# A change to a kernel

A Trainium2 kernel in raw Bass. Each change is traced through the code before it is run; then its result is given, and at the end why.

## The inputs

From the reference program:

~~~python
kernel_name = 'mk_vit_tower_d1_tok_img768_r4_b9e3fd'
~~~

The reference program's inputs, by name, type and shape:

~~~text
x: float32 [32, 3, 96, 96]
L0_tok_ln1_g: float32 [768]
L0_tok_ln1_b: float32 [768]
L0_tok_W: float32 [768, 192]
L0_tok_b: float32 [192]
L0_tok_ln2_g: float32 [192]
L0_tok_ln2_b: float32 [192]
L0_attn_in_proj_weight: float32 [576, 192]
L0_attn_in_proj_bias: float32 [576]
L0_attn_logit_scale: float32 [12, 1, 1]
L0_attn_head_scale: float32 [12, 1, 1]
L0_attn_out_w: float32 [192, 192]
L0_attn_out_b: float32 [192]
L0_ffn_w_in: float32 [1024, 192]
L0_ffn_g_in: float32 [192]
L0_ffn_w_out: float32 [192, 512]
L0_ffn_g_out: float32 [512]
~~~

## The kernel

This version passes the check below. Parts that the changes do not touch are left out, as marked.

~~~python
from contextlib import ExitStack
import concourse.bass as bass
from concourse import mybir
ALU = mybir.AluOpType
ACT = mybir.ActivationFunctionType
AX = mybir.AxisListType
F32 = mybir.dt.float32
BF16 = mybir.dt.bfloat16
I16 = mybir.dt.int16
I32 = mybir.dt.int32
P = 128
B, C, IMG = 32, 3, 96
PS = 16
G = IMG // PS
NPATCH = G * G
FEAT = C * PS * PS
KF = FEAT // P
D = 192
HC = D // 2
DR = D - P
H, DH = 12, 16
HP = H // 2
FF = 512
KH = FF // P
T = B * NPATCH // P
WHOLE = 4
WT = G // 2
LN_EPS, RMS_EPS, Q_EPS = 1e-5, 1e-6, 1e-5
NORM_EPS = 1e-12
QMAX = 127.0
LOGIT_MAX = 4.605170185988092
ROUND = 12582912.0
LOW = 16384.0
NORM_EPS4 = LN_EPS * RMS_EPS / (1.0 + RMS_EPS)
QUANT_GAIN = QMAX / Q_EPS / (1.0 + RMS_EPS) ** 0.5
Y_GAIN = Q_EPS / (QMAX * FF ** 0.5)
E5_GAIN = RMS_EPS * (Q_EPS / QMAX) ** 2 / 4.0
RSQRT_BITS = 1596981248.0
RSQRT_POLY = (-4.800725989352685, 9.406197882972911, -9.746409741798763, 6.813401626909552)
NORM_SCALE = 7.142061302335728
VAR_ON_DVE = tuple(range(T))
XH_ON_DVE = (0, 1, 2)
XH_ON_ACT = (3, 4, 5, 6, 7, 8)
COPIED_ON_DVE = (1, 2)
COPIED_ON_ACT = (3, 4, 5, 6, 7, 8)
WEIGHED_ON_DVE = (8,)
WEIGHED_ON_POOL = (0, 1, 2, 3, 4, 5, 6, 7)
UP_COPIED = (0, 1, 2, 3)
UP_READ = (4, 5, 6, 7, 8)
def vit_layer(nc, x, ln1_g, ln1_b, w_emb, b_emb, ln2_g, ln2_b, w_in_proj, b_in_proj, logit_scale,
              head_scale, w_out_proj, b_out_proj, w_ff_in, g_in, w_ff_out, g_out, out):
    ctx = ExitStack()
    with ctx:
        def sb(name, shape, dt=F32):
            return ctx.enter_context(nc.sbuf_tensor(name, shape, dt))
        def sem(name):
            return ctx.enter_context(nc.semaphore(name))
        bank = [ctx.enter_context(nc.psum_tensor(f"bank{k}", [P, 512], F32)) for k in range(8)]
# ... lines 59 to 87 left out
        wo_t = sb("wo_t", [P, KH, D], BF16)
# ... lines 89 to 93 left out
        ident_b = sb("ident_b", [P, P], BF16)
# ... lines 95 to 97 left out
        mround = sb("mround", [P, 2])
# ... lines 99 to 144 left out
        f_h = sb("f_h", [P, T, 1])
        e5 = sb("e5", [P, T, 1])
        th = sb("th", [P, 2, FF])
        yg = sb("yg", [P, 2, FF])
# ... lines 149 to 152 left out
        yw = sb("yw", [P, 3, FF])
# ... lines 154 to 158 left out
        qs5 = sb("qs5", [P, T, 1])
        yq = sb("yq", [P, 2, FF])
        yqT = sb("yqT", [P, 3, FF], BF16)
# ... lines 162 to 181 left out
                "p_bias_mm p_col p_wc p_bst p_mv p_biasc p_tab p_qkvT p_qkvE p_ls p_lse p_lsd p_hs p_oT p_oE "
                "p_abs_i p_abs_o p_sum p_mean p_inv p_wo1 p_wi1 p_wo2 p_wi2 p_woT p_woE p_wiT p_wiE p_fac "
                "xp0_ok xp_ok xpd_ok bst1_ok mv1_ok rs1_ok xTl_ps xTh_ps xTl_ok xTh_ok h0_ps h0s_ok ms2_ok "
                "rs2_ok hg_ok h_ok bst3_ok mv3_ok rs3_ok nm3_ok xh_ok xhd_ok xhT_ps xhT_ok qkv_ps sq_ok vx_ok "
                "ss_ok ssm_ok ng_ok nw_ok nv_ok np0_ok np1_ok np2_ok np3_ok qkn_ok qT_ok kT_ok s_ps mx_ok "
                "sm_ok pr_ok pT_ok o_ps rsum_ok on_ok oT_ps oT_ok a_ps h2_ok bst4_ok mv4_ok s4_ok p_gsc xc_ok "
                "ax4_ok ri4_ok qs4_ok an4_ok f_h_ok e5_ok xq_ok xqT_ps xqT_ok ff_ps th_ok yg_ok up_ok yyp_ok "
                "yy_ok ysq_ok yw_ok ywd_ok ms5_ok s5_ok ax5_ok ri5_ok qs5_ok an5_ok f2_ok yq_ok yqT_ps yqT_ok "
                "o2_ps out_ok").split())
        def qk_slots(s):
            return qkp[:, s, :, :, :, :].rearrange("p c a e d -> p (c a) e d")[:, :, 0:4:3, :]
        def q_slots(s):
            return qkp[:, s, 0, :, :, :][:, :, 0:4:3, :]
        w_v = yy[:, :, :].rearrange("p s f -> p (s f)")[:, 0:KF * D].rearrange("p (k d) -> p k d", d=D)
        abs_out = yw[:, :, :].rearrange("p s f -> p (s f)")
        def low_half(rows):
            return rows.bitcast(I16)[:, 0::2].bitcast(BF16)
        xT_lo, xT_hi = bank[0][:, :], bank[1][:, 0:FEAT - 512]
        yqT_bank = bank[0].bitcast(BF16)[:, 0:FF]
        yqT_bits = bank[0].bitcast(I16)[:, 0:FF]
        small_bank = bank[1][:, 0:2 * P].rearrange("p (c t) -> p c t", c=2)
        gate_ps, up_ps = bank[2], bank[3]
        xqT_bank = bank[3].bitcast(BF16)[:, 0:2 * P].rearrange("p (c t) -> p c t", c=2)
        xqT_bits = bank[3].bitcast(I16)[:, 0:2 * P].rearrange("p (c t) -> p c t", c=2)
        qk_ps = bank[4][:, 0:2 * D]
        sum_ps = bank[3][:, 0:2]
        v_ps = bank[5][:, 0:D]
        o_bank = bank[5][:, 0:H * (DH + 1)].rearrange("p (h d) -> p h d", h=H)
        sc_ps = bank[6][:, 0:H * B].rearrange("p (h m) -> p h m", h=H)
        mean_bank = bank[6][:, 0:D]
        bias_ps = bank[5][:, 0:D]
        emb_bank = bank[7][:, 0:D]
        proj_bank = bank[6][:, 0:D]
        last_bank = bank[7][:, 0:D]
        spare_bank = bank[7][:, 3 * P:4 * P]
        def wait_all(eng, freed):
            for done, count in freed:
                eng.wait_ge(done, count)
        def x_tile(t):
            return xs[:, t // WT, :, :, PS * (t % WT):PS * (t % WT) + PS]
        def x_flat(t):
            return xp[:, t % 3].rearrange("p c r w -> p (c r w)")
        def x_rows(t):
            return x_tile(t).rearrange("p c r w -> p (c r) w")
        def x_half(t, n):
            return x_rows(t)[:, 24 * n:24 * (n + 1), :]
        def load_emb(eng, s):
            eng.dma_start(w_emb_sb[:, C * s:C * (s + 1), :].rearrange("p c d -> p (c d)"),
                          w_emb[C * P * s:C * P * (s + 1), :].rearrange("(p c) d -> p (c d)", c=C)).then_inc(ld_emb, 16)
        def load_column(eng, dst, src, done):
            eng.dma_start(dst[:, :].rearrange("p (s c) -> p s c", s=2),
                          src.rearrange("(s p c) -> p s c", s=2, c=C)).then_inc(done, 16)
        def load_half_rows(eng, g, c, js, done):
            for j in js:
                h, half = (j, g) if g < 2 else (WHOLE + j % 2, j // 2)
                eng.dma_start(xs[32 * j:32 * j + 32, g, c, :, :],
                              x[:, c, PS * h:PS * (h + 1), PS * WT * half:PS * WT * (half + 1)]).then_inc(done, 16)
        def store(eng, t, js):
            eng.wait_ge(out_ok, t + 1)
            for j in js:
                patch = G * j + t if t < G else G * (WHOLE + j % 2) + WT * (j // 2) + t - G
                eng.dma_start(out[:, patch, :], h2_all[32 * j:32 * j + 32, t, :]).then_inc(stored, 16)
# ... lines 244 to 272 left out
        def _(pool):
            def c_id_set():
                pool.wait_ge(z_id, 1)
                nc.gpsimd.affine_select(out=ident[:, :], in_=ident[:, :], compare_op=ALU.not_equal, fill=1.0,
                                        base=0, pattern=[[-1, P]], channel_multiplier=1).then_inc(c_id, 1)
            def z_id_set():
                nc.gpsimd.memset(ident[:, :], 0.0).then_inc(z_id, 1)
            def c_ones_set():
                nc.gpsimd.memset(ones[:, :], 1.0).then_inc(c_ones, 1)
            def c_round_set():
                nc.gpsimd.memset(mround[:, 0:1], -LOW).then_inc(c_round, 1)
                nc.gpsimd.memset(mround[:, 1:2], ROUND + LOW).then_inc(c_round, 1)
            def c_div_set():
                nc.gpsimd.memset(ls_div[:, 1, :], 1.0).then_inc(c_div, 1)
            def c_vx_set():
                nc.gpsimd.memset(vx[:, :, :, DH:DH + 1], 1.0).then_inc(c_vx, 1)
            def c_pad_set():
                nc.gpsimd.memset(qkp[:, :, :, :, :, :], 0.0).then_inc(c_pad, 1)
            def c_eps_set():
                nc.gpsimd.memset(bst1[:, :, 12:14], 0.0).then_inc(c_eps, 1)
                nc.gpsimd.memset(bst1[:, :, 14:15], FEAT * LN_EPS).then_inc(c_eps, 1)
                nc.gpsimd.memset(bst3[:, :, 6:8], 0.0).then_inc(c_eps, 1)
                nc.gpsimd.memset(bst3[:, :, 8:9], D * LN_EPS).then_inc(c_eps, 1)
                nc.gpsimd.memset(bst4[:, :, 6:8], 0.0).then_inc(c_eps, 1)
                nc.gpsimd.memset(bst4[:, :, 8:9], D * NORM_EPS4).then_inc(c_eps, 1)
                nc.gpsimd.memset(h0s[:, :, D:D + 1], (D * LN_EPS) ** 0.5).then_inc(c_eps, 1)
            def c_half_set():
                nc.gpsimd.memset(mhalf[:, :], -0.5).then_inc(c_half, 1)
                nc.gpsimd.memset(mfour[:, :], -4.0).then_inc(c_half, 1)
            def c_idb_set():
                pool.wait_ge(c_id, 1)
                nc.gpsimd.tensor_copy(ident_b[:, :], ident[:, :]).then_inc(c_idb, 1)
            def lsd_():
                pool.wait_ge(p_lse, 1)
                pool.wait_ge(c_div, 1)
                nc.gpsimd.tensor_scalar(ls_div[:, :, :], ls_div[:, :, :], NORM_SCALE, None, ALU.mult).then_inc(p_lsd, 1)
            def whs_():
                pool.wait_ge(ld_o, 48)
                for r in range(2):
                    w = w_o_raw[:, r, :].rearrange("p (h d) -> p h d", h=H)
                    nc.gpsimd.tensor_tensor(out=w, in0=w, in1=hs_bc[0:HC, :].unsqueeze(2).to_broadcast([HC, H, DH]), op=ALU.mult).then_inc(p_hs, 1)
            def wfac_():
                pool.wait_ge(p_mean, 2)
                nc.gpsimd.tensor_scalar(wfac[:, 0:1], wmean[:, 0:1], 0.5 * Q_EPS / QMAX ** 2, None, ALU.mult).then_inc(p_fac, 1)
                nc.gpsimd.tensor_scalar(wfac[:, 1:2], wmean[:, 1:2], Q_EPS / QMAX ** 2, None, ALU.mult).then_inc(p_fac, 1)
            def rs1_(t):
                if t == 0:
                    pool.wait_ge(c_half, 2)
                pool.wait_ge(mv1_ok, t + 1)
                nc.gpsimd.tensor_tensor(out=rs1[:, t, :], in0=mv1[:, t, 1:2], in1=mhalf[:, :], op=ALU.pow).then_inc(rs1_ok, 1)
            def rs2_(t):
                pool.wait_ge(ms2_ok, t + 1)
                nc.gpsimd.tensor_tensor(out=rs2[:, t, :], in0=ms2[:, t, :], in1=mhalf[:, :], op=ALU.pow).then_inc(rs2_ok, 1)
            def hg_(t):
                if t == 0:
                    pool.wait_ge(ld_ln2, 32)
                pool.wait_ge(h0s_ok, t + 1)
                nc.gpsimd.tensor_tensor(out=hg[:, t % 3, :], in0=h0s[:, t % 3, 0:D], in1=g2_bc[:, :], op=ALU.mult).then_inc(hg_ok, 1)
            def rs3_(t):
                pool.wait_ge(mv3_ok, t + 1)
                nc.gpsimd.tensor_tensor(out=rs3[:, t, :], in0=mv3[:, t, 1:2], in1=mhalf[:, :], op=ALU.pow).then_inc(rs3_ok, 1)
            def nm3_(t):
                pool.wait_ge(rs3_ok, t + 1)
                nc.gpsimd.tensor_scalar(nm3[:, t, :], mv3[:, t, 0:1], rs3[:, t, :], -1.0, ALU.mult, ALU.mult).then_inc(nm3_ok, 1)
            def nw_(t):
                pool.wait_ge(ng_ok, t + 1)
                nc.gpsimd.tensor_tensor(out=rw[:, t, :], in0=ssm[:, t, :], in1=ry[:, t, :], op=ALU.mult).then_inc(nw_ok, 1)
            def nv_(t):
                pool.wait_ge(nw_ok, t + 1)
                nc.gpsimd.tensor_tensor(out=rv[:, t, :], in0=rw[:, t, :], in1=ry[:, t, :], op=ALU.mult).then_inc(nv_ok, 1)
            def s4_(t):
                pool.wait_ge(mv4_ok, t + 1)
                nc.gpsimd.tensor_tensor(out=s4[:, t, :], in0=mv4[:, t, 1:2], in1=mhalf[:, :], op=ALU.pow).then_inc(s4_ok, 1)
            def gsc_():
                pool.wait_ge(ld_gin, 16)
                nc.gpsimd.tensor_scalar(gin_s[:, :], gin_bc[:, :], QUANT_GAIN, 1.0, ALU.mult, ALU.mult).then_inc(p_gsc, 1)
            def an4_(t):
                pool.wait_ge(ax4_ok, t + 1)
                pool.wait_ge(s4_ok, t + 1)
                nc.gpsimd.tensor_scalar(an4[:, t, :], ax4[:, t, :], s4[:, t, :], QMAX, ALU.mult, ALU.max).then_inc(an4_ok, 1)
            def f_h_(t):
                if t == 0:
                    pool.wait_ge(p_fac, 2)
                pool.wait_ge(an4_ok, t + 1)
                nc.gpsimd.tensor_scalar(f_h[:, t, :], an4[:, t, :], wfac[:, 0:1], None, ALU.mult).then_inc(f_h_ok, 1)
            def e5_(t):
                if t == 0:
                    pool.wait_ge(c_half, 2)
                pool.wait_ge(f_h_ok, t + 1)
                nc.gpsimd.tensor_tensor(out=e5[:, t, :], in0=f_h[:, t, :], in1=mfour[:, :], op=ALU.pow).then_inc(e5_ok, 1)
            def yyp(t):
                pool.wait_ge(yg_ok, t + 1)
                n = UP_COPIED.index(t)
                pool.wait_ge(up_ok, n + 1)
                nc.gpsimd.tensor_tensor(out=yy[:, t % 3, :], in0=yg[:, t % 2, :], in1=ups[:, n % 2, :], op=ALU.mult).then_inc(yyp_ok, 1)
# ... lines 368 to 377 left out
            def ms5_(t):
                pool.wait_ge(ysq_ok, t + 1)
                pool.wait_ge(e5_ok, t + 1)
                nc.gpsimd.tensor_scalar(ms5[:, t, :], e5[:, t, :], E5_GAIN, ssy[:, t, :], ALU.mult, ALU.add).then_inc(ms5_ok, 1)
            def s5_(t):
                pool.wait_ge(ms5_ok, t + 1)
                nc.gpsimd.tensor_tensor(out=s5[:, t, :], in0=ms5[:, t, :], in1=mhalf[:, :], op=ALU.pow).then_inc(s5_ok, 1)
            def an5_(t):
                pool.wait_ge(ax5_ok, t + 1)
                pool.wait_ge(s5_ok, t + 1)
                nc.gpsimd.tensor_scalar(an5[:, t, :], ax5[:, t, :], s5[:, t, :], QMAX, ALU.mult, ALU.max).then_inc(an5_ok, 1)
            def f2_(t):
                pool.wait_ge(an5_ok, t + 1)
                nc.gpsimd.tensor_scalar(f2[:, t, :], an5[:, t, :], wfac[:, 1:2], None, ALU.mult).then_inc(f2_ok, 1)
# ... lines 392 to 405 left out
        def _(act):
# ... lines 407 to 412 left out
            def tab_():
                act.wait_ge(c_round, 2)
                nc.scalar.activation(warm_act[:, :], mround[:, 0:1], ACT.Copy).then_inc(p_tab, 1)
            def qkvE_():
                act.wait_ge(p_qkvT, 1)
                for b in range(3):
                    nc.scalar.activation(w_qkv[0:HC, :, :].rearrange("p c n -> p (c n)")[:, 4 * HC * b:4 * HC * (b + 1)],
                                         bank[4 + b][0:HC, 0:4 * HC], ACT.Copy).then_inc(p_qkvE, 1)
            def lse_():
                act.wait_ge(p_ls, 1)
                nc.scalar.activation(ls_div[:, 0, :], ls_min[:, :], ACT.Exp, scale=-2.0).then_inc(p_lse, 1)
            def woEp_():
                act.wait_ge(p_oT, 1)
                nc.scalar.activation(w_o[0:HC, :, :].rearrange("p c n -> p (c n)"), bank[6][0:HC, 0:2 * D], ACT.Copy).then_inc(p_oE, 1)
            def absi_():
                act.wait_ge(ld_wi, 16)
                nc.scalar.activation(abs_out.rearrange("p (k d) -> p k d", d=D), wi_raw[:, :, :], ACT.Abs, accum_out=wabs[:, 0:1]).then_inc(p_abs_i, 1)
            def abso_():
                act.wait_ge(ld_wo, 16)
                act.wait_ge(p_abs_i, 1)
                nc.scalar.activation(abs_out[0:HC, 0:2 * FF], wo_raw[:, :, :].rearrange("p k d -> p (k d)"), ACT.Abs,
                                         accum_out=wabs[0:HC, 1:2]).then_inc(p_abs_o, 1)
            def wo1_():
                act.wait_ge(p_inv, 1)
                act.wait_ge(c_round, 2)
                nc.scalar.activation(wo_raw[:, :, :], wo_raw[:, :, :], ACT.Identity, bias=mround[0:HC, 1:2], scale=winv[0:HC, 1:2]).then_inc(p_wo1, 1)
            def wi1_():
                act.wait_ge(p_inv, 1)
                act.wait_ge(c_round, 2)
                nc.scalar.activation(wi_raw[:, :, :], wi_raw[:, :, :], ACT.Identity, bias=mround[:, 1:2], scale=winv[:, 0:1]).then_inc(p_wi1, 1)
            def woE_():
                act.wait_ge(p_woT, 1)
                act.wait_ge(c_round, 2)
                nc.scalar.activation(wo_t[:, :, :].rearrange("p k d -> p (k d)"), bank[2].bitcast(I16)[:, 0:KH * D], ACT.Identity,
                                     bias=mround[:, 0:1]).then_inc(p_woE, 1)
            def wiE_():
                act.wait_ge(p_wiT, 1)
                nc.scalar.activation(wi_t[:, 0:2 * FF], bank[2].bitcast(I16)[:, :], ACT.Identity, bias=mround[:, 0:1]).then_inc(p_wiE, 1)
                nc.scalar.activation(wi_t[:, 2 * FF:3 * FF], bank[3].bitcast(I16)[:, 0:FF], ACT.Identity, bias=mround[:, 0:1]).then_inc(p_wiE, 1)
            def xp0(c):
                act.wait_ge(ld_x[c], 16 * 4)
                nc.scalar.activation(xp[:, 0, c, :, :], x_tile(0)[:, c], ACT.Copy).then_inc(xp0_ok, 1)
            def xp_(t):
                if t >= WT:
                    act.wait_ge(ld_xg[t // WT - 1], 16 * 4 * C)
                nc.scalar.activation(xp[:, t % 3, :, :, :], x_tile(t), ACT.Copy).then_inc(xp_ok, 1)
            def xTel(t):
                act.wait_ge(xTl_ps, t + 1)
                nc.scalar.activation(xT[:, t % 3, 0:512], xT_lo, ACT.Copy).then_inc(xTl_ok, 1)
            def xTeh(t):
                act.wait_ge(xTh_ps, t + 1)
                nc.scalar.activation(xT[:, t % 3, 512:FEAT], xT_hi, ACT.Copy).then_inc(xTh_ok, 1)
            def ms2_(t, *freed):
                if t == 0:
                    act.wait_ge(c_eps, 7)
                act.wait_ge(h0s_ok, t + 1)
                wait_all(act, freed)
                nc.scalar.activation(sqj[:, :], h0s[:, t % 3, :], ACT.Square, scale=D ** -0.5, accum_out=ms2[:, t, :]).then_inc(ms2_ok, 1)
            def xh_(t):
                act.wait_ge(nm3_ok, XH_ON_ACT.index(t) + 1)
                nc.scalar.activation(xh[:, t % 3, :], h_all[:, t, :], ACT.Identity, bias=nm3[:, t, :], scale=rs3[:, t, :]).then_inc(xh_ok, 1)
            def xhTe(t):
                act.wait_ge(xhT_ps, t + 1)
                nc.scalar.activation(xhT[0:HC, t % 3, :, :], small_bank[0:HC, :, :], ACT.Copy).then_inc(xhT_ok, 1)
            def sq_(t):
                act.wait_ge(qkv_ps, t + 1)
                nc.scalar.activation(sq[:, t % 2, :], qk_ps, ACT.Square).then_inc(sq_ok, 1)
            def vx_(t):
                if t == 0:
                    act.wait_ge(c_vx, 1)
                act.wait_ge(qkv_ps, t + 1)
                nc.scalar.activation(vx[:, t, :, 0:DH], v_ps.rearrange("p (h d) -> p h d", h=H), ACT.Copy).then_inc(vx_ok, 1)
            def pr_(t):
                act.wait_ge(sm_ok, t + 1)
                nc.scalar.activation(pr[:, t % 3, :, :], sm[:, t % 2, :, :], ACT.Exp).then_inc(pr_ok, 1)
            def oTe(t):
                act.wait_ge(oT_ps, t + 1)
                nc.scalar.activation(oT[0:HC, t % 3, :, :], small_bank[0:HC, :, :], ACT.Copy).then_inc(oT_ok, 1)
            def xq_(t):
                if t == 0:
                    act.wait_ge(c_round, 2)
                act.wait_ge(qs4_ok, t + 1)
                nc.scalar.activation(xq[:, t % 3, :], xc[:, t % 3, :], ACT.Identity, bias=mround[:, 1:2], scale=qs4[:, t, :]).then_inc(xq_ok, 1)
            def xqTe(t):
                act.wait_ge(xqT_ps, t + 1)
                nc.scalar.activation(xqT[:, t % 3, :, :], xqT_bits, ACT.Identity, bias=mround[:, 0:1]).then_inc(xqT_ok, 1)
            def th_(t):
                act.wait_ge(ff_ps, t + 1)
                act.wait_ge(f_h_ok, t + 1)
                nc.scalar.activation(th[:, t % 2, :], gate_ps[:, :], ACT.Tanh, scale=f_h[:, t, :]).then_inc(th_ok, 1)
            def upc(t):
                act.wait_ge(ff_ps, t + 1)
                nc.scalar.activation(ups[:, UP_COPIED.index(t) % 2, :], up_ps[:, :], ACT.Copy).then_inc(up_ok, 1)
            def ysq_(t, *freed):
                if t in UP_COPIED:
                    act.wait_ge(yyp_ok, UP_COPIED.index(t) + 1)
                else:
                    act.wait_ge(yy_ok, UP_READ.index(t) + 1)
                wait_all(act, freed)
                nc.scalar.activation(junk[:, :], yy[:, t % 3, :], ACT.Square, scale=Y_GAIN, accum_out=ssy[:, t, :]).then_inc(ysq_ok, 1)
            def yq_(t):
                act.wait_ge(qs5_ok, t + 1)
                nc.scalar.activation(yq[:, t % 2, :], yw[:, t % 3, :], ACT.Identity, bias=mround[:, 1:2], scale=qs5[:, t, :]).then_inc(yq_ok, 1)
            def yqTe(t):
                act.wait_ge(yqT_ps, t + 1)
                nc.scalar.activation(yqT[:, t % 3, :], yqT_bits, ACT.Identity, bias=mround[:, 0:1]).then_inc(yqT_ok, 1)
            xp0(1); xp0(0); xp0(2); xTel(0); xTeh(0); xTel(1); xTeh(1); ms2_(0); xTel(2); xTeh(2); ms2_(1); qkvE_()
            xhTe(0); lse_(); xp_(3); xp_(4); sq_(0); xTel(3); xTeh(3); xhTe(1); xTel(4); xp_(5); vx_(0); ms2_(2); xTel(5)
            ms2_(3, (ms2_ok, 3)); xTeh(4); xTeh(5); sq_(1); woEp_(); xp_(6); vx_(1); xp_(7); xp_(8); xTel(6); xh_(3)
            xhTe(2); absi_(); ms2_(4); pr_(0); vx_(2); xTeh(6); sq_(2); ms2_(5, (ms2_ok, 5)); abso_(); xhTe(3); oTe(0)
            ms2_(6); xTeh(7); pr_(1); xh_(4); xTel(7); vx_(3); sq_(3); pr_(2); xhTe(4); wo1_(); oTe(1); ms2_(7); wi1_()
            xTel(8); xTeh(8); sq_(4); pr_(3); oTe(2); vx_(4); wiE_(); xq_(0); xh_(5); xqTe(0); ms2_(8); xhTe(5); th_(0)
            xh_(6); sq_(5); vx_(5); upc(0); oTe(3); xq_(1); woE_(); xqTe(1); xhTe(6); pr_(4); th_(1); ysq_(0); sq_(6)
            vx_(6); upc(1); xh_(7); xq_(2); xhTe(7); xqTe(2); th_(2); xq_(3); oTe(4); pr_(5); upc(2); vx_(7); ysq_(1)
            sq_(7); pr_(6); xh_(8); ysq_(2, (ysq_ok, 2)); oTe(5); xqTe(3); yq_(0); xhTe(8); oTe(6); th_(3); yqTe(0); upc(3)
            sq_(8); xq_(4); ysq_(3); xqTe(4); xq_(5); yq_(1); pr_(7); xqTe(5); vx_(8); yqTe(1); th_(4); yq_(2); xq_(6)
            th_(5); pr_(8); oTe(7); ysq_(4); ysq_(5, (ysq_ok, 5)); xqTe(6); yqTe(2); th_(6); oTe(8); yq_(3); xq_(7); yq_(4)
            xqTe(7); ysq_(6); yqTe(3); th_(7); yqTe(4); xq_(8); yq_(5); xqTe(8); ysq_(7); yqTe(5); th_(8); yq_(6); yq_(7)
            yqTe(6); ysq_(8); yqTe(7); yq_(8); yqTe(8); tab_()
            store(act, T - 1, (2, 3))
        @block.tensor
        def _(pe):
            def fill(t, *freed):
                if t == 0:
                    pe.wait_ge(c_ones, 1)
                wait_all(pe, freed)
                for k in range(2):
                    nc.tensor.matmul(spare_bank, ones[:, :], ones[:, :], start=True, stop=True)
            def spare(b, *freed):
                wait_all(pe, freed)
                nc.tensor.matmul(bank[b][:, 3 * P:4 * P], ones[:, :], ones[:, :], start=True, stop=True)
            def bmm_():
                pe.wait_ge(ld_emb, 32)
                pe.wait_ge(ld_b1, 32)
                pe.wait_ge(c_ones, 1)
                for k in range(KF):
                    nc.tensor.matmul(bias_ps, b1_sb[:, k:k + 1].to_broadcast([P, P]), w_emb_sb[:, k, :], start=(k == 0), stop=False)
                nc.tensor.matmul(bias_ps, ones[0:1, :], b_emb_row[:, :], start=False, stop=True).then_inc(p_bias_mm, 1)
            def cmm_():
                pe.wait_ge(c_ones, 1)
                for k in range(KF):
                    pe.wait_ge(p_wv, k + 1)
                    mm = nc.tensor.matmul(mean_bank, ones[:, :], w_v[:, k, :], start=(k == 0), stop=(k == KF - 1))
                mm.then_inc(p_col, 1)
            def qkvT_():
                pe.wait_ge(ld_qkv, 32)
                pe.wait_ge(c_id, 1)
                for c in range(2):
                    for r in range(6):
                        b, n = divmod(6 * c + r, 4)
                        mm = nc.tensor.transpose(bank[4 + b][0:HC, HC * n:HC * (n + 1)], w_qkv_raw[:, r, HC * c:HC * (c + 1)], ident[0:HC, 0:HC])
                mm.then_inc(p_qkvT, 1)
            def woTp_():
                pe.wait_ge(p_hs, 2)
                pe.wait_ge(c_id, 1)
                for c in range(2):
                    for r in range(2):
                        mm = nc.tensor.transpose(bank[6][0:HC, D * c + HC * r:D * c + HC * (r + 1)],
                                                 w_o_raw[:, r, HC * c:HC * (c + 1)], ident[0:HC, 0:HC])
                mm.then_inc(p_oT, 1)
            def wsum_():
                pe.wait_ge(p_abs_o, 1)
                pe.wait_ge(p_abs_i, 1)
                pe.wait_ge(c_ones, 1)
                nc.tensor.matmul(sum_ps[:, 0:1], ones[:, :], wabs[:, 0:1], start=True, stop=True)
                nc.tensor.matmul(sum_ps[:, 1:2], ones[0:HC, :], wabs[0:HC, 1:2], start=True, stop=True).then_inc(p_sum, 1)
            def woT_(*freed):
                pe.wait_ge(p_wo2, 1)
                pe.wait_ge(c_idb, 1)
                wait_all(pe, freed)
                for k in range(KH):
                    for r in range(2):
                        mm = nc.tensor.transpose(bank[2].bitcast(BF16)[:, D * k + HC * r:D * k + HC * (r + 1)],
                                                 low_half(wo_raw[:, r, P * k:P * (k + 1)]), ident_b[0:HC, 0:HC])
                mm.then_inc(p_woT, 1)
            def wiT_():
                pe.wait_ge(p_wi2, 1)
                pe.wait_ge(c_idb, 1)
                up_t, gate_t, rest_t = (bank[2].bitcast(BF16)[:, 0:FF], bank[2].bitcast(BF16)[:, FF:2 * FF], bank[3].bitcast(BF16)[:, 0:FF])
                for k in range(4):
# ... lines 593 to 596 left out
                    mm = nc.tensor.transpose(rest_t[0:DR, cols], low_half(wi_raw[:, k, 0:DR]), ident_b[:, :])
                mm.then_inc(p_wiT, 1)
            def xTl(t, *freed):
                if t == 0:
                    pe.wait_ge(c_id, 1)
                if t == 0:
                    pe.wait_ge(xp0_ok, 2)
                elif t in COPIED_ON_DVE:
                    pe.wait_ge(xpd_ok, COPIED_ON_DVE.index(t) + 1)
                else:
                    pe.wait_ge(xp_ok, COPIED_ON_ACT.index(t) + 1)
                wait_all(pe, freed)
                pixels = x_flat(t)
                for k in range(4):
                    mm = nc.tensor.transpose(xT_lo[:, P * k:P * (k + 1)], pixels[:, P * k:P * (k + 1)], ident[:, :])
                mm.then_inc(xTl_ps, 1)
            def xTh(t, *freed):
                pe.wait_ge(xTl_ps, t + 1)
                wait_all(pe, freed)
                if t == 0:
                    pe.wait_ge(xp0_ok, 3)
                pixels = x_flat(t)
                for k in range(4, KF):
                    mm = nc.tensor.transpose(xT_hi[:, P * (k - 4):P * (k - 3)], pixels[:, P * k:P * (k + 1)], ident[:, :])
                mm.then_inc(xTh_ps, 1)
            def emb(t, *freed):
                if t == 0:
                    pe.wait_ge(p_wc, 2)
                pe.wait_ge(xTl_ok, t + 1)
                pe.wait_ge(xTh_ok, t + 1)
                wait_all(pe, freed)
                for k in range(KF):
                    mm = nc.tensor.matmul(emb_bank, xT[:, t % 3, P * k:P * (k + 1)], w_emb_c[:, 3 * (k % 2) + k // 2, :], start=(k == 0),
                                          stop=(k == KF - 1))
                mm.then_inc(h0_ps, 1)
            def xhT_(t, *freed):
                if t in XH_ON_DVE:
                    pe.wait_ge(xhd_ok, XH_ON_DVE.index(t) + 1)
                else:
                    pe.wait_ge(xh_ok, XH_ON_ACT.index(t) + 1)
                wait_all(pe, freed)
                for c in range(2):
                    mm = nc.tensor.transpose(small_bank[0:HC, c, :], xh[:, t % 3, HC * c:HC * (c + 1)], ident[:, :])
                mm.then_inc(xhT_ps, 1)
            def qkv(t, *freed):
                if t == 0:
# ... lines 643 to 647 left out
                for dst, cols in ((qk_ps, slice(0, 2 * D)), (v_ps, slice(2 * D, 3 * D))):
                    nc.tensor.matmul(dst, xhT[:, t % 3, 0, :], w_qkv[:, 0, cols], start=True, stop=False)
                    mm = nc.tensor.matmul(dst, xhT[0:HC, t % 3, 1, :], w_qkv[0:HC, 1, cols], start=False, stop=True)
                mm.then_inc(qkv_ps, 1)
            def sc(t, *freed):
                pe.wait_ge(kT_ok, t + 1)
                pe.wait_ge(qT_ok, t + 1)
                wait_all(pe, freed)
                s = t % 3
                for a in range(HP):
                    for j in range(4):
                        q = slice(32 * j, 32 * j + 32)
                        mm = nc.tensor.matmul(bank[6][q, 2 * B * a:2 * B * (a + 1)], qT[q, s, B * a:B * (a + 1)],
                                              kT[q, s, 2 * B * a:2 * B * (a + 1)], start=True, stop=True)
                mm.then_inc(s_ps, 1)
            def pv(t, *freed):
                pe.wait_ge(pT_ok, t + 1)
                pe.wait_ge(vx_ok, t + 1)
                wait_all(pe, freed)
                s = t % 3
                for h in range(H):
                    for j in range(4):
                        q = slice(32 * j, 32 * j + 32)
                        mm = nc.tensor.matmul(o_bank[q, h, :], pT[q, s, B * h:B * (h + 1)], vx[q, t, h, :], start=True, stop=True)
                mm.then_inc(o_ps, 1)
            def oT_(t, *freed):
                pe.wait_ge(on_ok, t + 1)
                wait_all(pe, freed)
                for c in range(2):
                    mm = nc.tensor.transpose(small_bank[0:HC, c, :], on[:, t % 3, HC * c:HC * (c + 1)], ident[:, :])
                mm.then_inc(oT_ps, 1)
            def proj(t, *freed):
                if t == 0:
                    pe.wait_ge(ld_o, 48)
                    pe.wait_ge(p_oE, 1)
                    pe.wait_ge(c_row, 2)
                pe.wait_ge(oT_ok, t + 1)
                wait_all(pe, freed)
                nc.tensor.matmul(proj_bank, oT[:, t % 3, 0, :], w_o[:, 0, :], start=True, stop=False)
                nc.tensor.matmul(proj_bank, oT[0:HC, t % 3, 1, :], w_o[0:HC, 1, :], start=False, stop=True).then_inc(a_ps, 1)
            def xqT_(t, *freed):
                if t == 0:
                    pe.wait_ge(c_idb, 1)
                pe.wait_ge(xq_ok, t + 1)
                wait_all(pe, freed)
                nc.tensor.transpose(xqT_bank[:, 0, :], low_half(xq[:, t % 3, 0:P]), ident_b[:, :])
                nc.tensor.transpose(xqT_bank[:, 1, :], low_half(xq[:, t % 3, DR:D]), ident_b[:, :]).then_inc(xqT_ps, 1)
            def ff1(t, *freed):
                if t == 0:
                    pe.wait_ge(p_wiE, 2)
                pe.wait_ge(xqT_ok, t + 1)
                wait_all(pe, freed)
                nc.tensor.matmul(gate_ps[:, :], xqT[:, t % 3, 0, :], wi_t[:, FF:2 * FF], start=True, stop=False)
                nc.tensor.matmul(up_ps[:, :], xqT[:, t % 3, 1, :], wi_t[:, 0:FF], start=True, stop=False)
                nc.tensor.matmul(gate_ps[:, :], xqT[DR:P, t % 3, 1, :], wi_t[DR:P, 2 * FF:3 * FF], start=False, stop=True)
                nc.tensor.matmul(up_ps[:, :], xqT[0:DR, t % 3, 0, :], wi_t[0:DR, 2 * FF:3 * FF], start=False, stop=True).then_inc(ff_ps, 1)
            def yqT_(t, *freed):
                pe.wait_ge(yq_ok, t + 1)
                wait_all(pe, freed)
                for k in range(KH):
                    mm = nc.tensor.transpose(yqT_bank[:, P * k:P * (k + 1)], low_half(yq[:, t % 2, P * k:P * (k + 1)]), ident_b[:, :])
                mm.then_inc(yqT_ps, 1)
            def ff2(t, *freed):
                if t == 0:
                    pe.wait_ge(p_woE, 1)
                pe.wait_ge(yqT_ok, t + 1)
                wait_all(pe, freed)
                for k in range(KH):
                    mm = nc.tensor.matmul(last_bank, yqT[:, t % 3, P * k:P * (k + 1)], wo_t[:, k, :], start=(k == 0), stop=(k == KH - 1))
                mm.then_inc(o2_ps, 1)
            fill(0); fill(1); fill(2); fill(3); fill(4); fill(5); bmm_(); cmm_(); spare(7); xTl(0); spare(7); spare(7)
            spare(7); spare(7); xTh(0); spare(7); xTl(1, (xTl_ok, 1)); emb(0); xTh(1); xTl(2, (xTl_ok, 2)); spare(4)
            xTh(2, (xTh_ok, 2)); emb(1, (h0s_ok, 1)); qkvT_(); xhT_(0, (xTh_ok, 3)); emb(2); qkv(0); xTl(3); xTh(3)
            woTp_(); xTl(4, (xTl_ok, 4)); xhT_(1, (xTh_ok, 4)); emb(3); xTh(4, (xhT_ok, 2)); xTl(5)
            qkv(1, (qkn_ok, 1), (vx_ok, 1)); xTh(5, (xTh_ok, 5)); emb(4); sc(0, (p_oE, 1)); xhT_(2); xTl(6)
            emb(5, (h0s_ok, 5)); xTh(6, (xhT_ok, 3)); qkv(2, (qkn_ok, 2)); sc(1); pv(0, (vx_ok, 3)); xhT_(3, (xTh_ok, 7))
            emb(6); oT_(0, (xhT_ok, 4)); xTl(7); wsum_(); proj(0, (sm_ok, 2)); xTh(7); qkv(3, (qkn_ok, 3))
            sc(2, (h2_ok, 1)); xhT_(4); emb(7); pv(1, (vx_ok, 4)); oT_(1, (xhT_ok, 5)); pv(2); proj(1); xTl(8); xTh(8)
            sc(3, (h2_ok, 2)); qkv(4, (on_ok, 3)); oT_(2, (xTh_ok, 9)); wiT_(); emb(8); pv(3, (vx_ok, 5)); xqT_(0); xhT_(5)
            proj(2); ff1(0); qkv(5, (on_ok, 4)); oT_(3); sc(4); woT_((yg_ok, 1)); spare(7); spare(7); spare(7); xqT_(1)
            xhT_(6); proj(3, (sm_ok, 5)); ff1(1); qkv(6, (qkn_ok, 6)); spare(7); spare(7); spare(7); spare(7)
            pv(4, (vx_ok, 7)); xhT_(7); xqT_(2); sc(5); ff1(2, (yg_ok, 2)); oT_(4); qkv(7, (qkn_ok, 7)); sc(6)
            pv(5, (vx_ok, 8)); spare(7); spare(7); proj(4, (sm_ok, 7)); oT_(5); xqT_(3); pv(6); xhT_(8, (oT_ok, 6))
            proj(5, (h2_ok, 5)); spare(7); oT_(6, (xhT_ok, 9)); ff1(3); yqT_(0); proj(6, (h2_ok, 6)); qkv(8, (qkn_ok, 8))
            sc(7, (h2_ok, 7)); xqT_(4); spare(7); spare(7); spare(7); spare(7); spare(7); xqT_(5); spare(7); spare(7)
            yqT_(1); spare(7); spare(7); ff1(4, (xqT_ok, 6)); pv(7, (vx_ok, 9)); spare(7); sc(8); ff2(0)
            ff1(5, (yy_ok, 1)); spare(4); oT_(7); spare(4); spare(4); spare(4); spare(4); spare(4); proj(7); yqT_(2)
# ... lines 735 to 741 left out
        def _(dve):
            def c_row_set():
                nc.vector.memset(xhT[HC:HC + 1, :, :, :], 1.0).then_inc(c_row, 1)
                nc.vector.memset(oT[HC:HC + 1, :, :, :], 1.0).then_inc(c_row, 1)
            def wrow_():
                dve.wait_ge(ld_emb, 32)
                nc.vector.tensor_reduce(wrow[:, :], w_emb_sb[:, :, :], AX.X, ALU.add).then_inc(p_wrow, 1)
            def wneg_():
                dve.wait_ge(p_wrow, 1)
                nc.vector.tensor_scalar(wrow_m[:, :], wrow[:, :], 1.0 / D, None, ALU.mult).then_inc(p_wneg, 1)
            def wv_():
                dve.wait_ge(p_wneg, 1)
                dve.wait_ge(ld_g1, 16)
                for k in range(KF):
                    nc.vector.tensor_scalar(w_v[:, k, :], w_emb_sb[:, k, :], wrow_m[:, k:k + 1], g1_sb[:, k:k + 1], ALU.subtract, ALU.mult).then_inc(p_wv, 1)
            def wc_():
                dve.wait_ge(p_col, 1)
                dve.wait_ge(p_wv, 6)
                for n in range(2):
                    k = slice(3 * n, 3 * n + 3)
                    nc.vector.scalar_tensor_tensor(out=w_emb_c[:, k, :], in0=mean_bank.unsqueeze(1).to_broadcast([P, 3, D]), scalar=-1.0 / FEAT,
                                                   in1=w_v[:, k, :], op0=ALU.mult, op1=ALU.add).then_inc(p_wc, 1)
            def bst0_():
                dve.wait_ge(p_bias_mm, 1)
                nc.vector.bn_stats(bst0[:, :], bias_ps).then_inc(p_bst, 1)
            def mv0_():
                dve.wait_ge(p_bst, 1)
                nc.vector.bn_aggr(mv0[:, :], bst0[:, :]).then_inc(p_mv, 1)
            def biasc_():
                dve.wait_ge(p_mv, 1)
                nc.vector.tensor_scalar(bias_emb[:, :], bias_ps, mv0[:, 0:1], None, ALU.subtract).then_inc(p_biasc, 1)
            def lsm_():
                dve.wait_ge(ld_ls, 16)
                nc.vector.tensor_scalar(ls_min[:, :], ls_bc[:, :], LOGIT_MAX, None, ALU.min).then_inc(p_ls, 1)
            def wmean_():
                dve.wait_ge(p_sum, 1)
                for n, size in ((0, 2 * FF * D), (1, FF * D)):
                    nc.vector.tensor_scalar(wmean[:, n:n + 1], sum_ps[:, n:n + 1], 1.0 / size, Q_EPS, ALU.mult, ALU.max).then_inc(p_mean, 1)
            def winv_():
                dve.wait_ge(p_mean, 2)
                nc.vector.reciprocal(winv[:, :], wmean[:, :]).then_inc(p_inv, 1)
            def wo2_():
                dve.wait_ge(p_wo1, 1)
                nc.vector.tensor_scalar(wo_raw[:, :, :], wo_raw[:, :, :], ROUND + LOW - 1.0, ROUND + LOW + 1.0, ALU.max, ALU.min).then_inc(p_wo2, 1)
            def wi2_():
                dve.wait_ge(p_wi1, 1)
                nc.vector.tensor_scalar(wi_raw[:, :, :], wi_raw[:, :, :], ROUND + LOW - 1.0, ROUND + LOW + 1.0, ALU.max, ALU.min).then_inc(p_wi2, 1)
            def xpd(t):
                for c in range(C if t < WT else 0):
                    dve.wait_ge(ld_x[c], 16 * 4)
                if t >= WT:
                    dve.wait_ge(ld_xg[t // WT - 1], 16 * 4 * C)
                nc.vector.tensor_copy(xp[:, t % 3, :, :, :], x_tile(t)).then_inc(xpd_ok, 1)
# ... lines 795 to 803 left out
            def mv1_(t):
                if t == 0:
                    dve.wait_ge(c_eps, 7)
                dve.wait_ge(bst1_ok, 2 * (VAR_ON_DVE.index(t) + 1))
                nc.vector.bn_aggr(mv1[:, t, :], bst1[:, t, :]).then_inc(mv1_ok, 1)
            def h0s_(t):
                if t == 0:
                    dve.wait_ge(p_biasc, 1)
                dve.wait_ge(h0_ps, t + 1)
                dve.wait_ge(rs1_ok, t + 1)
                nc.vector.scalar_tensor_tensor(out=h0s[:, t % 3, 0:D], in0=emb_bank, scalar=rs1[:, t, :], in1=bias_emb[:, :],
                                               op0=ALU.mult, op1=ALU.add).then_inc(h0s_ok, 1)
            def h_(t):
                if t == 0:
                    dve.wait_ge(ld_ln2, 32)
                dve.wait_ge(hg_ok, t + 1)
                dve.wait_ge(rs2_ok, t + 1)
                nc.vector.scalar_tensor_tensor(out=h_all[:, t, :], in0=hg[:, t % 3, :], scalar=rs2[:, t, :], in1=b2_bc[:, :],
                                               op0=ALU.mult, op1=ALU.add).then_inc(h_ok, 1)
            def bst3_(t):
                dve.wait_ge(h_ok, t + 1)
                nc.vector.bn_stats(bst3[:, t, 0:6], h_all[:, t, :]).then_inc(bst3_ok, 1)
            def mv3_(t):
                dve.wait_ge(bst3_ok, t + 1)
                nc.vector.bn_aggr(mv3[:, t, :], bst3[:, t, :]).then_inc(mv3_ok, 1)
            def xhd(t):
                dve.wait_ge(rs3_ok, t + 1)
                nc.vector.tensor_scalar(xh[:, t % 3, :], h_all[:, t, :], mv3[:, t, 0:1], rs3[:, t, :], ALU.subtract, ALU.mult).then_inc(xhd_ok, 1)
            def ss_(t):
                dve.wait_ge(sq_ok, t + 1)
                nc.vector.tensor_reduce(ss[:, t, :], sq[:, t % 2, :].rearrange("p (h d) -> p h d", d=DH), AX.X, ALU.add).then_inc(ss_ok, 1)
            def ssm_(t):
                if t == 0:
                    dve.wait_ge(p_lsd, 1)
                dve.wait_ge(ss_ok, t + 1)
                nc.vector.scalar_tensor_tensor(out=ssm[:, t, :], in0=ss[:, t, :], scalar=NORM_EPS * NORM_EPS,
                                               in1=ls_div[:, :, :].rearrange("p a h -> p (a h)"), op0=ALU.max, op1=ALU.mult).then_inc(ssm_ok, 1)
            def ng_(t):
                dve.wait_ge(ssm_ok, t + 1)
                nc.vector.tensor_scalar(ry[:, t, :].bitcast(I32), ssm[:, t, :].bitcast(I32), -0.5, RSQRT_BITS, ALU.mult, ALU.add).then_inc(ng_ok, 1)
            def np0_(t):
                dve.wait_ge(nv_ok, t + 1)
                nc.vector.scalar_tensor_tensor(out=rp[:, t, :], in0=rv[:, t, :], scalar=RSQRT_POLY[0], in1=rv[:, t, :],
                                               op0=ALU.add, op1=ALU.mult).then_inc(np0_ok, 1)
            def np1_(t):
                dve.wait_ge(np0_ok, t + 1)
                nc.vector.scalar_tensor_tensor(out=rp[:, t, :], in0=rp[:, t, :], scalar=RSQRT_POLY[1], in1=rv[:, t, :],
                                               op0=ALU.add, op1=ALU.mult).then_inc(np1_ok, 1)
            def np2_(t):
                dve.wait_ge(np1_ok, t + 1)
                nc.vector.scalar_tensor_tensor(out=rp[:, t, :], in0=rp[:, t, :], scalar=RSQRT_POLY[2], in1=rv[:, t, :],
                                               op0=ALU.add, op1=ALU.mult).then_inc(np2_ok, 1)
            def np3_(t):
                dve.wait_ge(np2_ok, t + 1)
                nc.vector.scalar_tensor_tensor(out=rn[:, t, :], in0=rp[:, t, :], scalar=RSQRT_POLY[3], in1=ry[:, t, :],
                                               op0=ALU.add, op1=ALU.mult).then_inc(np3_ok, 1)
            def qkn_(t):
                if t == 0:
                    dve.wait_ge(c_pad, 1)
                dve.wait_ge(np3_ok, t + 1)
                nc.vector.tensor_tensor(out=qk_slots(t % 2), in0=qk_ps.rearrange("p (a e d) -> p a e d", e=2, d=DH),
                                        in1=rn[:, t, :].rearrange("p (a e) -> p a e", e=2).unsqueeze(3).to_broadcast([P, 2 * HP, 2, DH]),
                                        op=ALU.mult).then_inc(qkn_ok, 1)
            def qT_(t):
                dve.wait_ge(qkn_ok, t + 1)
                nc.vector.transpose(qT[:, t % 3, :], q_slots(t % 2)).then_inc(qT_ok, 1)
            def kT_(t):
                dve.wait_ge(qkn_ok, t + 1)
                nc.vector.transpose(kT[:, t % 3, :], qkp[:, t % 2, 1, :, :, :].rearrange("p a e d -> p (a e d)")).then_inc(kT_ok, 1)
            def mx_(t):
                dve.wait_ge(s_ps, t + 1)
                nc.vector.tensor_reduce(mx[:, t, :], sc_ps, AX.X, ALU.max).then_inc(mx_ok, 1)
            def sm_(t):
                dve.wait_ge(mx_ok, t + 1)
                nc.vector.tensor_tensor(out=sm[:, t % 2, :, :], in0=sc_ps, in1=mx[:, t, :].unsqueeze(2).to_broadcast([P, H, B]),
                                        op=ALU.subtract).then_inc(sm_ok, 1)
            def pT_(t):
                dve.wait_ge(pr_ok, t + 1)
                nc.vector.transpose(pT[:, t % 3, :], pr[:, t % 3, :, :].rearrange("p h m -> p (h m)")).then_inc(pT_ok, 1)
            def rsum_(t):
                dve.wait_ge(o_ps, t + 1)
                nc.vector.reciprocal(rsum[:, t, :], o_bank[:, :, DH]).then_inc(rsum_ok, 1)
            def on_(t):
                dve.wait_ge(rsum_ok, t + 1)
                nc.vector.tensor_tensor(out=on[:, t % 3, :].rearrange("p (h d) -> p h d", h=H), in0=o_bank[:, :, 0:DH],
                                        in1=rsum[:, t, :].unsqueeze(2).to_broadcast([P, H, DH]), op=ALU.mult).then_inc(on_ok, 1)
            def h2_(t):
                dve.wait_ge(a_ps, t + 1)
                nc.vector.tensor_tensor(out=h2_all[:, t, :], in0=proj_bank, in1=h_all[:, t, :], op=ALU.add).then_inc(h2_ok, 1)
            def bst4_(t):
                dve.wait_ge(h2_ok, t + 1)
                nc.vector.bn_stats(bst4[:, t, 0:6], h2_all[:, t, :]).then_inc(bst4_ok, 1)
            def mv4_(t):
                dve.wait_ge(bst4_ok, t + 1)
                nc.vector.bn_aggr(mv4[:, t, :], bst4[:, t, :]).then_inc(mv4_ok, 1)
            def xc_(t):
                if t == 0:
                    dve.wait_ge(p_gsc, 1)
                dve.wait_ge(mv4_ok, t + 1)
                nc.vector.scalar_tensor_tensor(out=xc[:, t % 3, :], in0=h2_all[:, t, :], scalar=mv4[:, t, 0:1], in1=gin_s[:, :],
                                               op0=ALU.subtract, op1=ALU.mult).then_inc(xc_ok, 1)
            def ax4_(t):
                dve.wait_ge(xc_ok, t + 1)
                nc.vector.tensor_reduce(ax4[:, t, :], xc[:, t % 3, :], AX.X, ALU.max, apply_absolute_value=True).then_inc(ax4_ok, 1)
            def ri4_(t):
                dve.wait_ge(ax4_ok, t + 1)
                nc.vector.reciprocal(ri4[:, t, :], ax4[:, t, :]).then_inc(ri4_ok, 1)
            def qs4_(t):
                dve.wait_ge(ri4_ok, t + 1)
                dve.wait_ge(s4_ok, t + 1)
                nc.vector.tensor_scalar(qs4[:, t, :], ri4[:, t, :], QMAX, s4[:, t, :], ALU.mult, ALU.min).then_inc(qs4_ok, 1)
            def yg_(t):
                dve.wait_ge(th_ok, t + 1)
                nc.vector.scalar_tensor_tensor(out=yg[:, t % 2, :], in0=th[:, t % 2, :], scalar=1.0, in1=gate_ps[:, :], op0=ALU.add,
                                               op1=ALU.mult).then_inc(yg_ok, 1)
            def yy_(t):
                dve.wait_ge(yg_ok, t + 1)
                nc.vector.tensor_tensor(out=yy[:, t % 3, :], in0=yg[:, t % 2, :], in1=up_ps[:, :], op=ALU.mult).then_inc(yy_ok, 1)
            def ywd(t):
                if t == 8:
                    dve.wait_ge(ld_gout, 16)
                    dve.wait_ge(p_abs_o, 1)
                if t in UP_COPIED:
                    dve.wait_ge(yyp_ok, UP_COPIED.index(t) + 1)
                else:
                    dve.wait_ge(yy_ok, UP_READ.index(t) + 1)
                nc.vector.tensor_tensor(out=yw[:, t % 3, :], in0=yy[:, t % 3, :], in1=gout_bc[:, :], op=ALU.mult).then_inc(ywd_ok, 1)
            def ax5_(t):
                if t in WEIGHED_ON_DVE:
                    dve.wait_ge(ywd_ok, WEIGHED_ON_DVE.index(t) + 1)
                else:
                    dve.wait_ge(yw_ok, WEIGHED_ON_POOL.index(t) + 1)
                nc.vector.tensor_reduce(ax5[:, t, :], yw[:, t % 3, :], AX.X, ALU.max, apply_absolute_value=True).then_inc(ax5_ok, 1)
            def ri5_(t):
                dve.wait_ge(ax5_ok, t + 1)
                nc.vector.reciprocal(ri5[:, t, :], ax5[:, t, :]).then_inc(ri5_ok, 1)
            def qs5_(t):
                dve.wait_ge(ri5_ok, t + 1)
                dve.wait_ge(s5_ok, t + 1)
                nc.vector.tensor_scalar(qs5[:, t, :], ri5[:, t, :], QMAX, s5[:, t, :], ALU.mult, ALU.min).then_inc(qs5_ok, 1)
            def out_(t):
                dve.wait_ge(o2_ps, t + 1)
                dve.wait_ge(f2_ok, t + 1)
                nc.vector.scalar_tensor_tensor(out=h2_all[:, t, :], in0=last_bank, scalar=f2[:, t, :], in1=h2_all[:, t, :],
                                               op0=ALU.mult, op1=ALU.add).then_inc(out_ok, 1)
            wrow_(); wneg_(); wv_(); c_row_set(); bst0_(); wc_(); xpd(1); bst1_(0); bst1_(1); mv1_(0); mv1_(1); mv0_()
            xpd(2); biasc_(); h0s_(0); lsm_(); bst1_(2); mv1_(2); h_(0); bst3_(0); mv3_(0); h0s_(1); xhd(0); h_(1)
# ... lines 951 to 974 left out
_INS = ['x', 'L0_tok_ln1_g', 'L0_tok_ln1_b', 'L0_tok_W', 'L0_tok_b', 'L0_tok_ln2_g', 'L0_tok_ln2_b',
        'L0_attn_in_proj_weight', 'L0_attn_in_proj_bias', 'L0_attn_logit_scale', 'L0_attn_head_scale',
        'L0_attn_out_w', 'L0_attn_out_b', 'L0_ffn_w_in', 'L0_ffn_g_in', 'L0_ffn_w_out', 'L0_ffn_g_out']
_OUTS = [((B, NPATCH, D), 'float32')]
def kernel(**inputs):
# ... lines 980 to 985 left out
    for name in _INS:
        a = _np.ascontiguousarray(inputs[name])
        arrays[f"in_{name}_dram"] = a
        args.append(nc.dram_tensor(f"in_{name}_dram", a.shape, _mybir.dt.from_np(a.dtype), kind="ExternalInput").ap())
    for i, (shape, dtype) in enumerate(_OUTS):
        dt = _mybir.dt.from_np(_np.dtype(dtype))
        args.append(nc.dram_tensor(f"out_{i}_dram", shape, dt, kind="ExternalOutput").ap())
# ... lines 993 to 997 left out
~~~

## The check

Each version is built for the chip and then run in the instruction-level simulator with its race detector on. The run must end, and the outputs must be finite and agree with the reference within bounds. A version can fail by a data race, a semaphore race, a deadlock, NaN or inf, wrong values, a read of memory that it has not written, or a refusal by the build. The simulator fills memory that was never written with NaN and refuses most reads of bytes that still belong to an earlier tile.

## Change 1, to the kernel above

~~~diff
--- before.py
+++ after.py
@@ -197,8 +197,8 @@
         def low_half(rows):
             return rows.bitcast(I16)[:, 0::2].bitcast(BF16)
         xT_lo, xT_hi = bank[0][:, :], bank[1][:, 0:FEAT - 512]
-        yqT_bank = bank[0].bitcast(BF16)[:, 0:FF]
-        yqT_bits = bank[0].bitcast(I16)[:, 0:FF]
+        yqT_home = [bank[b].bitcast(BF16)[:, 0:FF] for b in range(2)]
+        yqT_bits = [bank[b].bitcast(I16)[:, 0:FF] for b in range(2)]
         small_bank = bank[1][:, 0:2 * P].rearrange("p (c t) -> p c t", c=2)
         gate_ps, up_ps = bank[2], bank[3]
         xqT_bank = bank[3].bitcast(BF16)[:, 0:2 * P].rearrange("p (c t) -> p c t", c=2)
@@ -214,6 +214,8 @@
         proj_bank = bank[6][:, 0:D]
         last_bank = bank[7][:, 0:D]
         spare_bank = bank[7][:, 3 * P:4 * P]
+        def parts(t):
+            return [(0, slice(0, FF))] if t < T - 1 else [(0, slice(0, FF // 2)), (1, slice(FF // 2, FF))]
         def wait_all(eng, freed):
             for done, count in freed:
                 eng.wait_ge(done, count)
@@ -499,7 +501,8 @@
             def th_(t):
                 act.wait_ge(ff_ps, t + 1)
                 act.wait_ge(f_h_ok, t + 1)
-                nc.scalar.activation(th[:, t % 2, :], gate_ps[:, :], ACT.Tanh, scale=f_h[:, t, :]).then_inc(th_ok, 1)
+                for _, q in parts(t):
+                    nc.scalar.activation(th[:, t % 2, q], gate_ps[:, q], ACT.Tanh, scale=f_h[:, t, :]).then_inc(th_ok, 1)
             def upc(t):
                 act.wait_ge(ff_ps, t + 1)
                 nc.scalar.activation(ups[:, UP_COPIED.index(t) % 2, :], up_ps[:, :], ACT.Copy).then_inc(up_ok, 1)
@@ -512,10 +515,13 @@
                 nc.scalar.activation(junk[:, :], yy[:, t % 3, :], ACT.Square, scale=Y_GAIN, accum_out=ssy[:, t, :]).then_inc(ysq_ok, 1)
             def yq_(t):
                 act.wait_ge(qs5_ok, t + 1)
-                nc.scalar.activation(yq[:, t % 2, :], yw[:, t % 3, :], ACT.Identity, bias=mround[:, 1:2], scale=qs5[:, t, :]).then_inc(yq_ok, 1)
+                for _, q in parts(t):
+                    nc.scalar.activation(yq[:, t % 2, q], yw[:, t % 3, q], ACT.Identity, bias=mround[:, 1:2],
+                                         scale=qs5[:, t, :]).then_inc(yq_ok, 1)
             def yqTe(t):
-                act.wait_ge(yqT_ps, t + 1)
-                nc.scalar.activation(yqT[:, t % 3, :], yqT_bits, ACT.Identity, bias=mround[:, 0:1]).then_inc(yqT_ok, 1)
+                for n, q in parts(t):
+                    act.wait_ge(yqT_ps, t + 1 + n)
+                    nc.scalar.activation(yqT[:, t % 3, q], yqT_bits[n][:, q], ACT.Identity, bias=mround[:, 0:1]).then_inc(yqT_ok, 1)
             xp0(1); xp0(0); xp0(2); xTel(0); xTeh(0); xTel(1); xTeh(1); ms2_(0); xTel(2); xTeh(2); ms2_(1); qkvE_()
             xhTe(0); lse_(); xp_(3); xp_(4); sq_(0); xTel(3); xTeh(3); xhTe(1); xTel(4); xp_(5); vx_(0); ms2_(2); xTel(5)
             ms2_(3, (ms2_ok, 3)); xTeh(4); xTeh(5); sq_(1); woEp_(); xp_(6); vx_(1); xp_(7); xp_(8); xTel(6); xh_(3)
@@ -702,18 +708,20 @@
                 nc.tensor.matmul(gate_ps[:, :], xqT[DR:P, t % 3, 1, :], wi_t[DR:P, 2 * FF:3 * FF], start=False, stop=True)
                 nc.tensor.matmul(up_ps[:, :], xqT[0:DR, t % 3, 0, :], wi_t[0:DR, 2 * FF:3 * FF], start=False, stop=True).then_inc(ff_ps, 1)
             def yqT_(t, *freed):
-                pe.wait_ge(yq_ok, t + 1)
-                wait_all(pe, freed)
-                for k in range(KH):
-                    mm = nc.tensor.transpose(yqT_bank[:, P * k:P * (k + 1)], low_half(yq[:, t % 2, P * k:P * (k + 1)]), ident_b[:, :])
-                mm.then_inc(yqT_ps, 1)
+                wait_all(pe, freed)
+                for n, q in parts(t):
+                    pe.wait_ge(yq_ok, t + 1 + n)
+                    for k in range(q.start // P, q.stop // P):
+                        mm = nc.tensor.transpose(yqT_home[n][:, P * k:P * (k + 1)], low_half(yq[:, t % 2, P * k:P * (k + 1)]), ident_b[:, :])
+                    mm.then_inc(yqT_ps, 1)
             def ff2(t, *freed):
                 if t == 0:
                     pe.wait_ge(p_woE, 1)
-                pe.wait_ge(yqT_ok, t + 1)
-                wait_all(pe, freed)
-                for k in range(KH):
-                    mm = nc.tensor.matmul(last_bank, yqT[:, t % 3, P * k:P * (k + 1)], wo_t[:, k, :], start=(k == 0), stop=(k == KH - 1))
+                wait_all(pe, freed)
+                for n, q in parts(t):
+                    pe.wait_ge(yqT_ok, t + 1 + n)
+                    for k in range(q.start // P, q.stop // P):
+                        mm = nc.tensor.matmul(last_bank, yqT[:, t % 3, P * k:P * (k + 1)], wo_t[:, k, :], start=(k == 0), stop=(k == KH - 1))
                 mm.then_inc(o2_ps, 1)
             fill(0); fill(1); fill(2); fill(3); fill(4); fill(5); bmm_(); cmm_(); spare(7); xTl(0); spare(7); spare(7)
             spare(7); spare(7); xTh(0); spare(7); xTl(1, (xTl_ok, 1)); emb(0); xTh(1); xTl(2, (xTl_ok, 2)); spare(4)
@@ -913,11 +921,12 @@
                 dve.wait_ge(s4_ok, t + 1)
                 nc.vector.tensor_scalar(qs4[:, t, :], ri4[:, t, :], QMAX, s4[:, t, :], ALU.mult, ALU.min).then_inc(qs4_ok, 1)
             def yg_(t):
-                dve.wait_ge(th_ok, t + 1)
-                nc.vector.scalar_tensor_tensor(out=yg[:, t % 2, :], in0=th[:, t % 2, :], scalar=1.0, in1=gate_ps[:, :], op0=ALU.add,
-                                               op1=ALU.mult).then_inc(yg_ok, 1)
+                for n, q in parts(t):
+                    dve.wait_ge(th_ok, t + 1 + n)
+                    nc.vector.scalar_tensor_tensor(out=yg[:, t % 2, q], in0=th[:, t % 2, q], scalar=1.0, in1=gate_ps[:, q], op0=ALU.add,
+                                                   op1=ALU.mult).then_inc(yg_ok, 1)
             def yy_(t):
-                dve.wait_ge(yg_ok, t + 1)
+                dve.wait_ge(yg_ok, t + len(parts(t)))
                 nc.vector.tensor_tensor(out=yy[:, t % 3, :], in0=yg[:, t % 2, :], in1=up_ps[:, :], op=ALU.mult).then_inc(yy_ok, 1)
             def ywd(t):
                 if t == 8:
~~~

### Trace

1. The diff, hunk by hunk.
 - `yqT_bank` becomes the list `yqT_home` over banks 0 and 1, and `yqT_bits` becomes a list too.
 - `parts(t)` is added: one whole part for t below 8, two halves of 256 columns for t = 8.
 - `th_` (ACT) makes one activation per part, reading `gate_ps` (bank 2), writing `th`, incrementing `th_ok`.
 - `yq_` and `yqTe` (ACT) run per part, touching `yq`, `yw`, `yqT`, banks 0 and 1, `yq_ok`, `yqT_ps` and `yqT_ok`.
 - `yqT_` and `ff2` (PE) run per part; their `wait_all` now precedes the data wait.
 - `yg_` (DVE) runs per part, reading `th` and `gate_ps`; `yy_` waits for `t + len(parts(t))`.

2. Constants. T = 32 * 36 / 128 = 9, so the last tile is 8. For t = 0 and t = 4, `parts` gives `[(0, slice(0, 512))]`. The waits are then `t + 1 + 0`, k runs over 0..3 and the bank is `yqT_home[0]`. Waits, operands and counts equal those of the old version. Only tile 8 changes.

3. Counts for tile 8. Do the totals fit the waits? `th_ok` stands at 8 after tile 7 and rises to 9 and 10. `yg_` waits for 9, then 10. `yg_ok` also rises to 9 and 10, and `yy_` waits for 8 + 2 = 10, so both halves of `yg` exist before the whole-row multiply. `yq_ok` goes 9, 10 against `yqT_` waits 9, 10. `yqT_ps` goes 9, 10 against `yqTe` waits 9, 10. `yqT_ok` goes 9, 10 against `ff2` waits 9, 10. Each semaphore is raised by one engine whose instructions complete in order, so a given value has one meaning. `yyp` waits on `yg_ok` only for t in 0..3 and is not affected. No deadlock or semaphore race appears here.

4. Order of `wait_all` and the data waits in `yqT_` and `ff2`. Could the swap form a cycle? Both waits stood before any transpose or matmul in the old code too, and both had to hold. Swapping two monotone waits on one queue changes nothing that is released. The calls for tile 8 and their `freed` pairs lie in the lines left out; their values are not guessed.

5. Transposes of tile 8. Part 0 takes k = 0, 1 and writes bank 0, bf16 columns 0..255. Part 1 takes k = 2, 3 and writes bank 1, bf16 columns 256..511. `yqTe` reads `yqT_bits[0][:, 0:256]` and `yqT_bits[1][:, 256:512]`. These are the same bytes under matching 2-byte views, and pairs fill aligned words. While ACT evacuates bank 0, PE may write bank 1. Different banks do not collide.

6. Is bank 1 free when part 1 is transposed? Its earlier users are `xT_hi` and `small_bank`. Its last reader is `oTe(8)`, and ACT issues `oTe(8)` well before `yq_(8)`. The PE waits for `yq_ok` 10 before writing. ACT is strict FIFO, and in addition the data chain `oT_ok` 9, `proj(8)`, `h2_(8)` leads to `yq_(8)`. That closes the reuse.

7. Buffers of tile 8. `yq` slot 0 was last read by `yqT_(6)`. ACT runs `yqTe(7)`, which waits for `yqT_ps` 8, before `yq_(8)`, so the transposes of tile 6 are finished. `yqT` slot 2 was last read by `ff2(5)`. The halves write the same bytes as the former whole write and no earlier than it did. The reading `ff2(8)` takes columns 0..255 after 9 and 256..511 after 10, which matches the writes.

8. Accumulation in `ff2(8)`. The flags are `start` at k = 0 and `stop` at k = 3 over both parts. No other matmul is issued between the parts, so no spare clears the bits of bank 7. `mm` after the loop is the k = 3 matmul, so `o2_ps` is raised once. Values hold.

9. Operand legality. The half slices are contiguous fp32 on `th`, `yg` and `gate_ps`. `yg_` has one PSUM tensor input and one SBUF tensor input, which VectorE may read. No new allocation is made.

10. The gate halves. Both `th_` parts read `gate_ps[:, q]`, and `gate_ps` is `bank[2]` alone. The ACT queue issues:
 - Tanh of columns 0..255, then `th_ok` = 9;
 - Tanh of columns 256..511, then `th_ok` = 10.
 The DVE queue issues:
 - a wait for 9, then `scalar_tensor_tensor` with `in1=gate_ps[:, 0:256]`;
 - a wait for 10, then columns 256..511.
 Is anything between the first DVE read and the second Tanh? The DVE instruction needs only 9. The second Tanh waits for nothing beyond `ff_ps` and `f_h_ok`, already met. Neither names the other, so ACT reads bank 2 columns 256..511 while DVE reads bank 2 columns 0..255, both over all 128 partitions.

11. Does a disjoint column range save it? No byte is written by both, and both accesses are reads, so values in plain memory would be sound. The Trainium skill's page "PSUM — Partial Sum Buffer" says otherwise for the bank: any two different engines in one bank and quadrant at once collide, reads against reads included, also at disjoint columns. Half of a 512-column bank is still one 2 KiB bank.

12. Does the overlap really occur? The second Tanh takes several hundred nanoseconds for 256 elements and follows the first directly. The DVE half becomes ready exactly when the first Tanh completes. If DVE is free at that point the two run together. In the old version `yg_` waited for the single Tanh over the whole row, so ACT had left bank 2 before DVE entered. The split removes that order for tile 8 only.

13. Other pairs on the same bank. `yg_` part 1 waits for 10, so ACT is done with bank 2 by then. `yy_` reads bank 3 on DVE, after both halves. `ff1(8)` wrote bank 2 before `ff_ps` 9, and no later ff1 writes it. The unordered pair of step 10 is the only one.

14. Weighing. Counts, buffers, bank 1 reuse and accumulation are sound, so hang, wrong values and unwritten reads are unlikely. What remains is the unordered ACT read and DVE read of bank 2 in tile 8, a PSUM bank conflict under the stated rule. The doubt is whether the check reports a pair of reads on disjoint columns; if it does not, the version should pass. The forecast is a bank conflict, held with moderate confidence.

Verdict before the run: it fails with a data race (chance of passing: 42 in 100).

### Result

The version failed with a data race.

~~~text
PsumBankConflict: PSUM bank conflict (core 0): DVE READ(bank2) and the earlier Activation READ(bank2) both use PSUM bank 2, partitions 0-31, and nothing orders them: the earlier instruction is Activation instruction #158 and engine DVE is only synchronized with Activation instructions through #157.
Prior Instruction I-829 : ACT Activation out=[dt.float32@th_set+256:[[1024, 128], [1, 256]]] in=[dt.float32@bank2_set+256:[[512, 128], [1, 256]], 0, dt.float32@f_h_set+8:[[9, 128], [1, 1]], 0] func=ActivationFunctionType.Tanh  update:S[th_ok]++1
Current Instruction I-2885 : DVE TensorScalarPtr wait:S[th_ok]>=9 out=[dt.float32@yg_set:[[1024, 128], [1, 256]]] in=[dt.float32@th_set:[[1024, 128], [1, 256]], 1, dt.float32@bank2_set:[[512, 128], [1, 256]]] op0=AluOpType.add reverse0=False op1=AluOpType.mult reverse1=False apply_transpose=False is_tensor_scalar_addr=False is_scalar_tensor_tensor=True is_tensor_tensor_scan=False negate_second_output=False  update:S[yg_ok]++1
~~~

## Trying a fix

Step 10 found it: Activation #158 is the second Tanh of tile 8, on bank 2 columns 256 to 511, while the DVE read of columns 0 to 255 waits only for `th_ok` 9, hence "through #157". The first DVE half needs `th_ok` 10.

~~~diff
--- before.py
+++ after.py
@@ -922,6 +922,6 @@
                 nc.vector.tensor_scalar(qs4[:, t, :], ri4[:, t, :], QMAX, s4[:, t, :], ALU.mult, ALU.min).then_inc(qs4_ok, 1)
             def yg_(t):
-                for n, q in parts(t):
-                    dve.wait_ge(th_ok, t + 1 + n)
+                dve.wait_ge(th_ok, t + len(parts(t)))
+                for _, q in parts(t):
                     nc.vector.scalar_tensor_tensor(out=yg[:, t % 2, q], in0=th[:, t % 2, q], scalar=1.0, in1=gate_ps[:, q], op0=ALU.add,
                                                    op1=ALU.mult).then_inc(yg_ok, 1)
~~~

For tile 8 both DVE halves now follow `th_ok` 10, so ACT has left bank 2; for tiles 0 to 7 the wait stays `t + 1`. The two Tanh raise the count to 10 without waiting for `yg_`, so no cycle arises. The quantised halves use separate banks and keep their counts. The remaining risk is a second fault around the split transposes or the left-out `freed` pairs, which the first one hid; it looks small. Chance of passing: 88 in 100.

The patched version passed the check.

The pass confirms that waiting for both Tanh of tile 8 before the first DVE half removes the bank 2 conflict, and no second fault shows in the simulator; the patched version was not run on a chip. The patch cures the fault. It gives up the overlap of the second Tanh with the first `yg_` half, while the split of the quantised row over banks 0 and 1 stays.

## Why change 1 failed

The deciding rule is stated by the message and by the Trainium skill's page "PSUM — Partial Sum Buffer": two different engines in one bank and the same partitions need an order, reads against reads and disjoint columns included. Before the change, one Tanh over the whole gate row raised `th_ok` once per tile, so the wait for `t + 1` also put every ACT read of that row before DVE entered the bank.

A chip would be harmed if the reads overlap: the same page measures an ACT read with a DVE read on one bank and quadrant as a collision error with wrong data. This kernel was not run on a chip.

The trace in hindsight. The forecast of the trace was right, and steps 10 to 12 decided it. One clause of step 7 is false: the halves do not all write "no earlier" than the former whole write. The first half of `yqTe(8)` waits for `yqT_ps` 9, which now comes after two transposes instead of four, so it may write `yqT` slot 2 earlier than before. Step 7 also named `ff2(5)` as the last reader of that slot but quoted no line that orders it before `yqTe(8)`. Step 4 left the `freed` pairs of tile 8 open because those calls are left out. The doubt in step 14, whether two reads of disjoint columns are reported, is settled: they are. The patched version keeps the split of `yq_`, `yqT_`, `yqTe` and `ff2` over banks 0 and 1, so that part holds in the simulator.

To carry over. When an evacuation of one PSUM bank is cut into column parts so that a second engine can start earlier, check that every access of the one engine and every access of the other in the same bank and the same 32-partition quadrant are ordered, in either direction. Disjoint columns and pure reads do not exempt a pair.
